# A change to a kernel

A Trainium2 kernel in raw Bass for eight cores. Each change is traced through the code before it is run; then its result is given, and at the end why.

## The inputs

From the reference program:

~~~python
kernel_name = 'mk_prb_d1_jaxref_2048_8f03e5'
def setup_inputs(seed: int = 0):
    np.random.seed(seed)
    _w = jnp.asarray
    def _L0_attn_setup():
        import jax, jax.numpy as jnp
        import numpy as np
        N_HEADS = 16
        D_HEAD = 128
        D_MODEL = 2048
        MAXLEN = 2048
        key = jax.random.key(seed)
        ks = jax.random.split(key, 9)
        b, t = (2, 2048)
        hd = N_HEADS * D_HEAD
        init = 0.02
        return {'x': jax.random.normal(ks[0], (b, t, D_MODEL), dtype=jnp.float32), 'Wq': jax.random.normal(ks[1], (D_MODEL, hd), dtype=jnp.float32) * init, 'bq': jnp.zeros((hd,), dtype=jnp.float32), 'Wk': jax.random.normal(ks[2], (D_MODEL, hd), dtype=jnp.float32) * init, 'bk': jnp.zeros((hd,), dtype=jnp.float32), 'Wv': jax.random.normal(ks[3], (D_MODEL, hd), dtype=jnp.float32) * init, 'bv': jnp.zeros((hd,), dtype=jnp.float32), 'Wo': jax.random.normal(ks[4], (hd, D_MODEL), dtype=jnp.float32) * init, 'bo': jnp.zeros((D_MODEL,), dtype=jnp.float32)}
    _L0_attn_in = _L0_attn_setup()
    def _L0_ffn_setup():
        import jax, jax.numpy as jnp
        import numpy as np
        GROUP_SIZE = 64
        def ternary_quant(w_fp32, g=GROUP_SIZE):
            w = w_fp32.astype(jnp.bfloat16)
            w_g = w.reshape(-1, g)
            scale = jnp.clip(jnp.mean(jnp.abs(w_g), axis=-1, keepdims=True), 1e-08, None)
            q = jnp.clip(jnp.round(w_g / scale), -1, 1)
            w_hat = (q * scale).reshape(w.shape)
            return w + jax.lax.stop_gradient(w_hat - w)
        def rms_norm(x):
            eps = jnp.finfo(x.dtype).eps.astype(jnp.float32)
            xf = x.astype(jnp.float32)
            inv = jax.lax.rsqrt(jnp.mean(xf * xf, axis=-1, keepdims=True) + eps)
            return (xf * inv).astype(x.dtype)
        key = jax.random.key(seed)
        k1, k2, k3 = jax.random.split(key, 3)
        B, S, D = (2, 2048, 2048)
        H = 4 * D
        x = jax.random.normal(k1, (B, S, D), dtype=jnp.float32).astype(jnp.bfloat16)
        w_gate_up = jax.random.normal(k2, (2 * H, D), dtype=jnp.float32) * 0.02
        w_proj = jax.random.normal(k3, (D, H), dtype=jnp.float32) * 0.02
        return {'x': x, 'w_gate_up': w_gate_up, 'w_proj': w_proj}
    _L0_ffn_in = _L0_ffn_setup()
    _d = {
        "L0_attn_x": _L0_attn_in["x"],
        "L0_attn_Wq": _L0_attn_in["Wq"],
        "L0_attn_bq": _L0_attn_in["bq"],
        "L0_attn_Wk": _L0_attn_in["Wk"],
        "L0_attn_bk": _L0_attn_in["bk"],
        "L0_attn_Wv": _L0_attn_in["Wv"],
        "L0_attn_bv": _L0_attn_in["bv"],
        "L0_attn_Wo": _L0_attn_in["Wo"],
        "L0_attn_bo": _L0_attn_in["bo"],
        "L0_ffn_w_gate_up": _L0_ffn_in["w_gate_up"],
        "L0_ffn_w_proj": _L0_ffn_in["w_proj"],
    }
    _x0 = _d["L0_attn_x"]
    _d["L0_attn_x"] = jax.random.normal(jax.random.fold_in(jax.random.key(seed), 1), (4, 2048, 2048), dtype=_x0.dtype)
    del _x0
    return _d
~~~

## The kernel

This version passes the check below. Parts that the changes do not touch are left out, as marked.

~~~python
import numpy as np
import ml_dtypes
import concourse.bass as bass
import concourse.mybir as mybir
from concourse.bass_utils import run_bass_kernel_spmd
BF = ml_dtypes.bfloat16
F32 = mybir.dt.float32
BF16 = mybir.dt.bfloat16
U32 = mybir.dt.uint32
AF = mybir.ActivationFunctionType
AL = mybir.AluOpType
AX = mybir.AxisListType
T = 2048
TQ = 1024
D = 2048
NH = 16
NC_ = 16
FFH = 8192
EPS_LN = 1e-5
EPS_RMS = float(np.finfo(np.float32).eps)
SCL = float(1.0 / np.float32(np.sqrt(np.float64(128))))
BIG = 1.0e30
NGU = 64
NDN = 32
NPR = NGU + NDN
HEAD4 = (("S", 0), ("S", 1), ("S", 2), ("F", 0), ("S", 3), ("S", 4), ("F", 1), ("B", 0),
         ("S", 5), ("F", 2), ("S", 6), ("S", 7), ("A", 0), ("F", 3))
HEAD8 = (("S", 0), ("S", 1), ("F", 0), ("S", 2), ("S", 3), ("F", 1), ("F", 2), ("S", 4), ("F", 3),
         ("B", 0), ("S", 5), ("F", 4), ("S", 6), ("F", 5), ("S", 7), ("F", 6), ("A", 0), ("F", 7))
def pieces(i):
    n = 256 * (i + 1)
    return [n] if i < 4 else [1024, n - 1024]
PIECE0 = [0, 1, 2, 3, 4, 6, 8, 10, 12]
def proj_units():
    units = []
    for b in range(16):
        units += [("V", 0, b), ("V", 1, b)]
    for cc in range(16):
        units += [("Q", cc, 0), ("Q", cc, 1)]
    units += [("K", 0, t) for t in range(4)]
    fills = []
    for h in range(NH):
        k = [("K", h + 1, t) for t in range(4)] if h + 1 < NH else []
        g = {1: 2, 2: 3}.get(h // 4)
        v = [("V", g, 4 * (h % 4) + t) for t in range(4)] if g else []
        f = [u for pair in zip(k, v) for u in pair] if k and v and h % 4 else k + v
        fills.append((len(units), f))
        units += f
    return units, fills
UNITS, FILLS = proj_units()
UNIT_AT = {u: n for n, u in enumerate(UNITS)}
def head_items(h):
    n = len(FILLS[h][1])
    return [x for x in (HEAD8 if n > 4 else HEAD4) if x[0] != "F" or x[1] < n]
def build_nc():
    nc = bass.Bass("TRN2", target_bir_lowering=False, dynamic_dma_scratch_size=8192)
    def din(name, shape, dt=F32):
        return nc.dram_tensor(name, shape, dt, kind="ExternalInput").ap()
# ... lines 59 to 62 left out
    wv_d = din("wv_p", [4, 128, 16 * 512])
    wo_d = din("wo_p", [16, 128, D])
    wf_d = din("wf_p", [NPR, 128, 4096])
    bias_d = din("bias_p", [128, 64])
    mask_d = din("mask_p", [128, 256])
    on4_d = din("on4", [128, 128], BF16)
    out_d = nc.dram_tensor("out", [16, 128, TQ], F32, kind="ExternalOutput").ap()
    acc_d = nc.dram_tensor("accd", [16, 128, TQ], F32, kind="Internal").ap()
    SB = nc.SBUF_PARTITION_SIZE_BYTES
    BASE = 8192 + 512
    KB = 1024
    def at(name, cols, dt, o):
        n = cols * (2 if dt == BF16 else 4)
        assert o >= BASE and o + n <= SB, (name, o, n)
        return nc.alloc_sbuf_tensor_at(name, [128, cols], dt, offset=o)
    o = BASE
    bias = at("bias", 64, F32, o); o += 256
    mask = at("mask", 256, F32, o); o += KB
    on4 = at("on4s", 128, BF16, o); o += 256
    onf = at("onf", 128, F32, o); o += 512
    bqs = at("bqs", 16, F32, o); o += 64
    st = [at("st%d" % i, 24, F32, o + 128 * i) for i in range(2)]; o += 256
    sm = [at("sm%d" % i, 8, F32, o + 32 * i) for i in range(4)]; o += 128
    C2 = o
    silu = [at("silu%d" % i, 512, F32, o + 2 * KB * i) for i in range(2)]; o += 4 * KB
    hsq = at("hsq", 512, F32, o); o += 2 * KB
    acc = at("acc", 1024, F32, o); o += 4 * KB
    gs = at("gs", 256, F32, o); o += KB
    ghi = at("ghi", 256, BF16, o); o += 512
    glo = at("glo", 256, BF16, o); o += 512
    sc = [at("sc%d" % i, 256, BF16, o + 512 * i) for i in range(2)]; o += KB
    RW = o
    w = [at("w%d" % i, 4096, BF16, RW + 8 * KB * i) for i in range(4)]
    a2 = at("a2", 4096, BF16, RW + 32 * KB)
    XO = RW + 40 * KB
    XT = [at("XT_own", 16 * TQ, BF16, XO)]
    HO = XO + 32 * KB
    assert HO + 128 * KB <= SB, (HO, SB)
    Hb = at("Hb", 64 * TQ, BF16, HO)
    V = [at("V%d" % i, 16 * 512, BF16, HO + 16 * KB * i) for i in range(2)]
    PTB = at("PTB", 16 * 512, BF16, HO + 32 * KB)
    WvB = at("WvB", 16 * 512, BF16, HO + 32 * KB)
    WvA = at("WvA", 16 * 512, BF16, HO + 48 * KB)
    XT.append(at("XT_oth", 16 * TQ, BF16, HO + 64 * KB))
    Qb = at("Qb", 16 * TQ, BF16, HO + 96 * KB)
    Xf = [at("Xf%d" % i, D, F32, HO + 96 * KB + 8 * KB * i) for i in range(3)]
    XN = [at("XN%d" % i, D, BF16, HO + 120 * KB + 4 * KB * i) for i in range(2)]
    KT = [at("KT%d" % i, T, BF16, C2 + 4 * KB * i) for i in range(2)]
    Ss = [at("Ss%d" % i, T, F32, RW + 8 * KB * i) for i in range(2)]
    Pb = [at("Pb%d" % i, T, BF16, RW + 16 * KB + 4 * KB * i) for i in range(2)]
    Wk = [at("Wk%d" % i, D, BF16, RW + 24 * KB + 4 * KB * i) for i in range(2)]
    PTA = at("PTA", 8 * 512, BF16, RW + 32 * KB)
    Wq = [at("Wq%d" % i, D, BF16, RW + 4 * KB * i) for i in range(6)]
# ... lines 116 to 121 left out
    PS = nc.alloc_psum_tensor("PS", [128, 4096], F32)
    def bank(n, lo=0, hi=512):
        return PS[:, n * 512 + lo:n * 512 + hi]
    names = ["cst", "misc", "dve", "x_ld0", "x_ld1", "x_ld2", "ln_var", "ln_std", "xn_done",
             "xt_st0", "xt_st1", "pu_mm", "pu_ev", "s_mm", "s_ev", "ex_done", "p_done",
             "pt_st0", "pt_st1", "pv_mm", "o_ev", "om_mm", "om_ev", "g_mm", "red", "hi_done",
             "lo_done", "sc_done", "abs_done", "qt_done", "pr_mm", "gu_mm", "silu_done", "h_done",
             "sq_done", "acc_done", "rms_mm", "rms_std", "inv_done", "dn_mm", "dn_ev",
             "wk_ld0", "wk_ld1", "wv2_ld", "wv3_ld"]
# ... lines 131 to 134 left out
    S = {n: nc.alloc_semaphore(n) for n in names}
    def w_stat(j, u, c):
        k = (u * 16 + c) * 128
        return w[j % 4][:, k:k + 128]
    def pe_unit(e, n):
        kind, a, b = UNITS[n]
        bk = 4 + n % 2
        if n >= 2:
            e.wait_ge(S["pu_ev"], n - 1)
        if kind == "V":
            if a < 2:
                e.wait_ge(S["xt_st%d" % (b % 2)], 16 * (b // 2 + 1))
            else:
                e.wait_ge(S["wv%d_ld" % a], 16)
            wv = WvB if a == 1 else WvA
            xt = XT[b % 2]
            for c in range(16):
                if a < 2 and b == 0 and c % 4 == 0:
                    e.wait_ge(S["wv%s_ld%d" % ("AB"[a], c // 4)], 16)
                ii = e.matmul(bank(bk), xt[:, c * TQ + (b // 2) * 128:c * TQ + (b // 2) * 128 + 128],
                              wv[:, c * 512:(c + 1) * 512], start=(c == 0), stop=(c == 15))
        elif kind == "Q":
            if b == 0:
                e.wait_ge(S["wq_ld%d" % (a % 6)], 16 * (a // 6 + 1))
            for c in range(16):
                mov = XT[b][:, c * TQ:(c + 1) * TQ].rearrange("p (k s) -> p k s", s=128)[:, :, 0:64]
                ii = e.matmul(bank(bk), Wq[a % 6][:, c * 128:(c + 1) * 128], mov,
                              start=(c == 0), stop=(c == 15))
        else:
            if b == 0:
                e.wait_ge(S["wk_ld%d" % (a % 2)], 16 * (a // 2 + 1))
            xt = XT[b // 2]
            for c in range(16):
                k = c * TQ + (b % 2) * 512
                ii = e.matmul(bank(bk), Wk[a % 2][:, c * 128:(c + 1) * 128], xt[:, k:k + 512],
                              start=(c == 0), stop=(c == 15))
        ii.then_inc(S["pu_mm"], 1)
    def pe_logits(e, h, i):
        kt = KT[h % 2]
        q = Qb[:, h * TQ + i * 128:h * TQ + i * 128 + 128]
        if i == 0:
            e.wait_ge(S["pu_ev"], UNIT_AT[("K", h, 3)] + 1)
        col = 0
        for k, n in enumerate(pieces(i)):
            m = 12 * h + PIECE0[i] + k
            if m >= 2:
                e.wait_ge(S["s_ev"], m - 1)
            for lo in range(0, n, 512):
                wd = min(512, n - lo)
                ii = e.matmul(bank(2 * (m % 2) + lo // 512, 0, wd), q,
                              kt[:, col:col + wd], start=True, stop=True)
                col += wd
            ii.then_inc(S["s_mm"], 1)
    def pe_pv(e, h, half):
        g = h // 4
        n = 4 * h + 2 * (half + 1)
        e.wait_ge(S["pu_ev"], UNIT_AT[("V", g, 15)] + 1)
        e.wait_ge(S["pt_st0"], 16 * n)
        e.wait_ge(S["pt_st1"], 16 * n)
        if h:
            e.wait_ge(S["o_ev"], 2 * h - 1 + half)
        last = 7 if half == 0 else 15
        pt = PTB if half else PTA
        for j in range(last + 1):
            i0 = max(0, j // 2 - 4 * half)
            ii = e.matmul(bank(6 + half, i0 * 128, 512),
                          V[g % 2][:, j * 512 + (h % 4) * 128:j * 512 + (h % 4) * 128 + 128],
                          pt[:, j * 512 + i0 * 128:(j + 1) * 512],
                          start=(j == 0), stop=(j == last))
        ii.then_inc(S["pv_mm"], 1)
    def pe_gsum(e, j):
        e.wait_ge(S["hi_done"], j + 1)
        if j >= 2:
            e.wait_ge(S["sc_done"], j - 1)
        e.matmul(bank(6 + j % 2, 0, 256), on4[:, :], ghi[:, :], start=True, stop=False)
        e.wait_ge(S["lo_done"], j + 1)
        e.matmul(bank(6 + j % 2, 0, 256), on4[:, :], glo[:, :], start=False,
                 stop=True).then_inc(S["g_mm"], 1)
    def pe_oproj(e, dd, half, h0, h1):
        for h in range(h0, h1):
            ii = e.matmul(bank(2 * (dd % 3) + half), Wo[dd % 3][:, h * 128:(h + 1) * 128],
                          Qb[:, h * TQ + half * 512:h * TQ + half * 512 + 512],
                          start=(h == 0), stop=(h == 15))
        return ii
    def pe_prog(e):
        for n in range(FILLS[0][0]):
            pe_unit(e, n)
        for h in range(NH):
            for kind, i in head_items(h):
                if kind == "S":
                    pe_logits(e, h, i)
                elif kind == "F":
                    pe_unit(e, FILLS[h][0] + i)
                elif kind == "A":
                    pe_pv(e, h, 0)
                elif h:
                    pe_pv(e, h - 1, 1)
        e.wait_ge(S["o_ev"], 30)
        e.wait_ge(S["pu_ev"], len(UNITS))
        for dd in (2, 0, 1):
            e.wait_ge(S["wo_ld%d" % dd], 16)
            if dd == 0:
                e.wait_ge(S["s_ev"], 12 * NH)
            for half in range(2):
                pe_oproj(e, dd, half, 0, 15)
        pe_pv(e, 15, 1)
        e.wait_ge(S["o_ev"], 32)
        for dd in range(16):
            if dd >= 3:
                e.wait_ge(S["wo_ld%d" % (dd % 3)], 16 * (dd // 3 + 1))
                e.wait_ge(S["om_ev"], 2 * (dd - 3) + 2)
            for half in range(2):
                pe_oproj(e, dd, half, 15 if dd < 3 else 0, 16).then_inc(S["om_mm"], 1)
            if dd == 8:
                pe_gsum(e, 0)
# ... lines 250 to 295 left out
    def act_unit(e, n):
        kind, a, b = UNITS[n]
        bk = 4 + n % 2
        e.wait_ge(S["pu_mm"], n + 1)
        if kind == "V":
            if a >= 2 and b == 0:
                e.wait_ge(S["pv_mm"], 8 * (a - 1))
            ii = e.activation(V[a % 2][:, b * 512:(b + 1) * 512], bank(bk), AF.Copy)
        elif kind == "Q":
            dst = Qb[:, :].rearrange("p (h i c r) -> p h i c r", h=16, i=8, c=16)[:, b::2, :, a, :]
            src = bank(bk).rearrange("p (k r i) -> p k i r", k=8, r=8)
            ii = e.activation(dst, src, AF.Identity, bias=bqs[:, a:a + 1], scale=-SCL)
        else:
            dst = KT[a % 2][:, :].rearrange("p (k s x) -> p k s x", s=2, x=128)
            dst = dst[:, 4 * (b % 2):4 * (b % 2) + 4, b // 2, :]
            src = bank(bk).rearrange("p (k x) -> p k x", x=128)
            ii = e.activation(dst, src, AF.Identity, bias=bias[:, 16 + a:17 + a])
        ii.then_inc(S["pu_ev"], 1)
    def act_std(e, b):
        e.wait_ge(S["ln_var"], b + 1)
        e.activation(sm[b % 2][:, 3:4], sm[b % 2][:, 2:3], AF.Sqrt).then_inc(S["ln_std"], 1)
    def act_exp(e, n):
        h, i = n // 8, n % 8
        nk = 256 * (i + 1)
        e.wait_ge(S["s_ev"], 12 * h + PIECE0[i + 1])
        e.activation(Ss[n % 2][:, 0:nk], Ss[n % 2][:, 0:nk], AF.Exp, bias=sm[n % 2][:, 4:5],
                     scale=-1.0, accum_out=sm[n % 2][:, 5:6]).then_inc(S["ex_done"], 1)
    def act_o(e, h, half):
        e.wait_ge(S["pv_mm"], 2 * h + half + 1)
        e.activation(Qb[:, h * TQ + half * 512:h * TQ + half * 512 + 512], bank(6 + half),
                     AF.Identity, bias=bias[:, 32 + h:33 + h]).then_inc(S["o_ev"], 1)
    def act_abs(e, j):
        e.wait_ge(S["w_ld%d" % (j % 4)], 16 * (j // 4 + 1))
        if j:
            e.wait_ge(S["qt_done"], j)
        e.activation(a2[:, :], w[j % 4][:, :], AF.Abs, scale=2.0).then_inc(S["abs_done"], 1)
    def act_hi(e, j):
        e.wait_ge(S["red"], j + 1)
        if j:
            e.wait_ge(S["g_mm"], j)
        e.activation(ghi[:, :], gs[:, :], AF.Copy).then_inc(S["hi_done"], 1)
    def act_silu(e, n):
        bk = 2 * ((n + 1) % 3)
# ... lines 339 to 342 left out
    def act_sq(e, n):
        j, half = n // 2, n % 2
        e.wait_ge(S["h_done"], n + 1)
        if n:
            e.wait_ge(S["acc_done"], n + 1)
        e.activation(hsq[:, :], Hb[:, j * TQ + half * 512:j * TQ + half * 512 + 512],
                     AF.Square).then_inc(S["sq_done"], 1)
    def act_prog(e):
        e.wait_ge(S["cst"], 48)
        e.activation(bqs[:, :], bias[:, 0:16], AF.Copy, scale=-SCL).then_inc(S["misc"], 1)
        e.wait_ge(S["misc"], 1)
        for b in range(4):
            act_std(e, b)
        for b in range(16):
            act_unit(e, 2 * b)
            act_unit(e, 2 * b + 1)
            if b + 4 < 16:
                act_std(e, b + 4)
        for n in range(32, FILLS[0][0]):
            act_unit(e, n)
        for h in range(NH):
            for kind, i in head_items(h):
                if kind == "S":
                    act_exp(e, 8 * h + i)
                elif kind == "F":
                    act_unit(e, FILLS[h][0] + i)
                elif kind == "A":
                    act_o(e, h, 0)
                elif h:
                    act_o(e, h - 1, 1)
        act_o(e, 15, 1)
        act_abs(e, 0)
        act_hi(e, 0)
        act_abs(e, 1)
        act_hi(e, 1)
        for j in range(NGU):
            if j:
                act_silu(e, 2 * j - 1)
            act_hi(e, j + 2)
            if j:
                act_sq(e, 2 * j - 1)
            act_silu(e, 2 * j)
            act_abs(e, j + 2)
            act_sq(e, 2 * j)
        act_silu(e, 2 * NGU - 1)
        act_hi(e, NGU + 2)
        act_sq(e, 2 * NGU - 1)
        act_abs(e, NGU + 2)
        e.wait_ge(S["rms_mm"], 1)
        e.wait_ge(S["dve"], dve_at["eps"])
        for half in range(2):
            ii = e.activation(inv[:, half * 512:(half + 1) * 512], bank(half), AF.Sqrt,
                              bias=sm[2][:, 0:1], scale=1.0 / FFH)
        ii.then_inc(S["rms_std"], 1)
        for j in range(NGU + 3, NPR):
            act_hi(e, j)
            act_abs(e, j)
    chain = [0]
    dve_at = {}
    def own(e, ii):
        ii.then_inc(S["dve"], 1)
        chain[0] += 1
        e.wait_ge(S["dve"], chain[0])
    def dve_ln(e, b):
        xf, s, m = Xf[b % 3], st[b % 2], sm[b % 2]
        e.wait_ge(S["x_ld%d" % (b % 3)], 16 * (b // 3 + 1))
        for k in range(4):
            ii = e.bn_stats(s[:, 6 * k:6 * k + 6], xf[:, k * 512:(k + 1) * 512])
        own(e, ii)
        if b >= 2:
            e.wait_ge(S["xn_done"], b - 1)
        own(e, e.bn_aggr(m[:, 0:2], s[:, :]))
        e.tensor_scalar(m[:, 2:3], m[:, 1:2], EPS_LN, None, AL.add).then_inc(S["ln_var"], 1)
        e.wait_ge(S["ln_std"], b + 1)
        own(e, e.reciprocal(m[:, 6:7], m[:, 3:4]))
        if b >= 2:
            e.wait_ge(S["xt_st%d" % (b % 2)], 16 * (b // 2))
        e.tensor_scalar(XN[b % 2][:, :], xf[:, :], m[:, 0:1], m[:, 6:7], AL.subtract,
                        AL.mult).then_inc(S["xn_done"], 1)
    def dve_evict(e, n):
        h, i = n // 8, n % 8
        s, m = Ss[n % 2], sm[n % 2]
        nk = 256 * (i + 1)
        ps = pieces(i)
        p0 = 12 * h + PIECE0[i]
        start = BIG
        col = 0
        if n >= 2:
            e.wait_ge(S["p_done"], n - 1)
        for k, c in enumerate(ps):
            src = 1024 * ((p0 + k) % 2)
            e.wait_ge(S["s_mm"], p0 + k + 1)
            lastp = k == len(ps) - 1
            c0 = c - 256 if lastp else c
            if lastp:
                ii = e.tensor_tensor(s[:, nk - 256:nk], PS[:, src + c0:src + c], mask[:, :],
                                     AL.add)
            if c0:
                ii = e.tensor_scalar(s[:, col:col + c0], PS[:, src:src + c0], 1.0, start,
                                     AL.mult, AL.min, accum_out=m[:, 6 + k:7 + k])
                start = m[:, 6 + k:7 + k]
            if lastp:
                own(e, ii)
                e.tensor_scalar(s[:, nk - 256:nk], s[:, nk - 256:nk], 1.0, start, AL.mult,
                                AL.min, accum_out=m[:, 4:5]).then_inc(S["s_ev"], 1)
            else:
                ii.then_inc(S["s_ev"], 1)
                e.wait_ge(S["s_ev"], p0 + k + 1)
            col += c
    def dve_norm(e, n):
        nk = 256 * (n % 8 + 1)
        m = sm[n % 2]
        e.wait_ge(S["ex_done"], n + 1)
        own(e, e.reciprocal(m[:, 3:4], m[:, 5:6]))
        if n >= 2:
            e.wait_ge(S["pt_st%d" % (n % 2)], 16 * (n // 2))
        e.tensor_scalar(Pb[n % 2][:, 0:nk], Ss[n % 2][:, 0:nk], m[:, 3:4], None,
                        AL.mult).then_inc(S["p_done"], 1)
    def dve_red(e, j):
        e.wait_ge(S["w_ld%d" % (j % 4)], 16 * (j // 4 + 1))
        if j:
            e.wait_ge(S["lo_done"], j)
            e.wait_ge(S["hi_done"], j)
        e.tensor_reduce(gs[:, :].rearrange("p (u m) -> p u m", u=2),
                        w[j % 4][:, :].rearrange("p (u c m) -> p u m c", u=2, c=16),
                        AX.X, AL.add, apply_absolute_value=True).then_inc(S["red"], 1)
    def dve_scale(e, j):
        e.wait_ge(S["g_mm"], j + 1)
# ... lines 471 to 490 left out
        j, half = n // 2, n % 2
        bk = 2 * ((n + 1) % 3)
# ... lines 493 to 499 left out
        half = n % 2
# ... lines 501 to 504 left out
    def dve_om(e, dd):
        for half in range(2):
            hs = slice(half * 512, (half + 1) * 512)
            e.wait_ge(S["om_mm"], 2 * dd + half + 1)
            if half == 0:
                e.wait_ge(S["xr_ld%d" % (dd % 2)], 16 * (dd // 2 + 1))
                if dd >= 2:
                    e.wait_ge(S["ev_st%d" % (dd % 2)], 16 * (dd // 2))
            e.scalar_tensor_tensor(ev[dd % 2][:, hs], bank(2 * (dd % 3) + half),
                                   bias[:, 48 + dd:49 + dd], xr[dd % 2][:, hs],
                                   AL.add, AL.add).then_inc(S["om_ev"], 1)
    def dve_out(e, dd):
        for half in range(2):
# ... lines 518 to 526 left out
            e.tensor_tensor(ost[dd % 3][:, hs], ost[dd % 3][:, hs], act_[dd % 3][:, hs],
                            AL.add).then_inc(S["dn_ev"], 1)
    def dve_prog(e):
        e.memset(onf[:, :], 1.0)
        own(e, e.memset(sm[2][:, 0:1], EPS_RMS))
        dve_at["eps"] = chain[0]
        e.wait_ge(S["cst"], 48)
        for b in range(16):
            dve_ln(e, b)
        for h in range(NH):
            for kind, i in head_items(h):
                if kind == "S":
                    n = 8 * h + i
                    dve_evict(e, n)
                    if n:
                        dve_norm(e, n - 1)
        dve_norm(e, 127)
        for dd in range(16):
            dve_om(e, dd)
            if dd == 4:
                e.memset(acc[:, :], 0.0).then_inc(S["acc_done"], 1)
                dve_red(e, 0)
            if dd == 8:
                dve_scale(e, 0)
                dve_quant(e, 0)
            if dd == 10:
                dve_red(e, 1)
            if dd == 13:
                dve_scale(e, 1)
        for j in range(NPR):
            if j + 2 < NPR:
                dve_red(e, j + 2)
            if 0 < j <= NGU:
                dve_h(e, 2 * j - 1)
            if j + 1 < NPR:
                dve_quant(e, j + 1)
            if 0 < j <= NGU:
                dve_acc(e, 2 * j - 1)
            if j + 2 < NPR:
                dve_scale(e, j + 2)
            if j < NGU:
                dve_h(e, 2 * j)
                dve_acc(e, 2 * j)
            if j == NGU:
                e.wait_ge(S["rms_std"], 1)
                e.reciprocal(inv[:, :], inv[:, :]).then_inc(S["inv_done"], 1)
            if j > NGU and (j - NGU) % 2 == 0:
                dve_out(e, (j - NGU) // 2 - 1)
        dve_out(e, 15)
    def pool_wk(e, h):
        if h >= 2:
            e.wait_ge(S["pu_mm"], UNIT_AT[("K", h - 2, 3)] + 1)
        e.dma_start(out=Wk[h % 2][:, :], in_=wk_d[h]).then_inc(S["wk_ld%d" % (h % 2)], 16)
    def pool_w(e, j):
        if j >= 4:
            e.wait_ge(S["gu_mm"] if j - 4 < NGU else S["dn_mm"],
                      2 * (j - 4) + 2 if j - 4 < NGU else j - 4 - NGU + 1)
        e.dma_start(out=w[j % 4][:, :].rearrange("p (u n) -> p u n", u=2),
                    in_=wf_d[j].rearrange("p (u n) -> p u n", u=2)).then_inc(
            S["w_ld%d" % (j % 4)], 16)
# ... lines 587 to 591 left out
    def pool_wv(e, tile, g, q, sem):
        e.dma_start(out=tile[:, q * 2048:(q + 1) * 2048],
                    in_=wv_d[g][:, q * 2048:(q + 1) * 2048]).then_inc(S[sem], 16)
    def pool_prog(e):
        for q in range(4):
            pool_wv(e, WvA, 0, q, "wvA_ld%d" % q)
        for q in range(4):
            pool_wv(e, WvB, 1, q, "wvB_ld%d" % q)
        for cc in range(16):
            if cc >= 6:
                e.wait_ge(S["pu_mm"], UNIT_AT[("Q", cc - 6, 1)] + 1)
            e.dma_start(out=Wq[cc % 6][:, :], in_=wq_d[cc]).then_inc(S["wq_ld%d" % (cc % 6)], 16)
        pool_wk(e, 0)
        pool_wk(e, 1)
        for h in range(NH):
            if h == 1:
                e.dma_start(out=WvA[:, :].rearrange("p (u n) -> p u n", u=4),
                            in_=wv_d[2].rearrange("p (u n) -> p u n", u=4)).then_inc(
                    S["wv2_ld"], 16)
            if h == 7:
                e.wait_ge(S["pu_mm"], UNIT_AT[("V", 2, 15)] + 1)
                e.dma_start(out=WvA[:, :].rearrange("p (u n) -> p u n", u=4),
                            in_=wv_d[3].rearrange("p (u n) -> p u n", u=4)).then_inc(
                    S["wv3_ld"], 16)
            if h + 2 < NH:
                pool_wk(e, h + 2)
        e.wait_ge(S["pu_mm"], len(UNITS))
        for dd in range(3):
            e.dma_start(out=Wo[dd][:, :], in_=wo_d[dd]).then_inc(S["wo_ld%d" % dd], 16)
        e.wait_ge(S["p_done"], 128)
        pool_w(e, 0)
        pool_w(e, 1)
        e.wait_ge(S["pt_st0"], 16 * 64)
        e.wait_ge(S["pt_st1"], 16 * 64)
        for dd in range(3, 16):
            e.wait_ge(S["om_mm"], 2 * (dd - 3) + 2)
            e.dma_start(out=Wo[dd % 3][:, :], in_=wo_d[dd]).then_inc(S["wo_ld%d" % (dd % 3)], 16)
            if dd == 8:
# ... lines 630 to 639 left out
    def sp_prog(e):
        e.dma_start(out=bias[:, :], in_=bias_d).then_inc(S["cst"], 16)
        e.dma_start(out=mask[:, :], in_=mask_d).then_inc(S["cst"], 16)
        e.dma_start(out=on4[:, :], in_=on4_d).then_inc(S["cst"], 16)
        for b in range(3):
            e.dma_start(out=Xf[b][:, :], in_=x_d[b]).then_inc(S["x_ld%d" % b], 16)
        for b in range(16):
# ... lines 647 to 652 left out
        for n in range(128):
            h, i = n // 8, n % 8
            half, k = i // 4, i % 4
            nb = 2 * (i + 1)
            e.wait_ge(S["p_done"], n + 1)
            if h and k == 0:
                e.wait_ge(S["pv_mm"], 2 * h - 1 + half)
            pt = (PTB if half else PTA)[:, :].rearrange("p (j q) -> p j q", q=512)
            e.dma_start(out=pt[:, 0:nb, k * 128:(k + 1) * 128], in_=Pb[n % 2][:, 0:nb * 128],
                        transpose=True).then_inc(S["pt_st%d" % (n % 2)], 16)
            if n == 124:
                e.wait_ge(S["pu_mm"], len(UNITS))
                for dd in range(2):
                    e.dma_start(out=xr[dd][:, :], in_=xt_d[dd]).then_inc(S["xr_ld%d" % dd], 16)
        for dd in range(16):
            e.wait_ge(S["om_ev"], 2 * dd + 2)
            e.dma_start(out=acc_d[dd], in_=ev[dd % 2][:, :]).then_inc(S["ev_st%d" % (dd % 2)], 16)
            if dd + 2 < 16:
# ... lines 671 to 688 left out
        def _(v):
            dve_prog(v)
        @block.tensor
        def _(t):
            pe_prog(t)
        @block.scalar
        def _(s):
            act_prog(s)
        @block.gpsimd
        def _(g):
            pool_prog(g)
        @block.sync
        def _(sy):
            sp_prog(sy)
    return nc
def offsets(half):
    c = np.arange(16).reshape(2, 8)
    c = c[::-1] if half else c
    return (16 * np.arange(8)[None, None, :] + c[:, :, None]).reshape(-1)
def host_prep(inputs):
    x = np.asarray(inputs["L0_attn_x"], np.float32)
    def rows(m):
        return np.asarray(m, np.float32).reshape(128, 16, -1)
    def tiles(m, order):
        t = m.reshape(128, 16, -1, 128)[:, :, order, :]
        return np.ascontiguousarray(t.transpose(2, 0, 1, 3)).reshape(len(order), 128, -1)
# ... lines 715 to 724 left out
    wf = np.concatenate([g, p], axis=0)
    bq = np.asarray(inputs["L0_attn_bq"], np.float32).reshape(16, 128)
    bk = np.asarray(inputs["L0_attn_bk"], np.float32).reshape(16, 128)
    bv = np.asarray(inputs["L0_attn_bv"], np.float32).reshape(16, 128)
    bo = np.asarray(inputs["L0_attn_bo"], np.float32).reshape(16, 128)
    on4 = np.kron(np.eye(32), np.ones((4, 4))).astype(BF)
    shared = {}
    for half in range(2):
# ... lines 733 to 735 left out
        later = off[None, :] > off[:, None]
        mask = np.zeros((128, 256), np.float32)
# ... lines 738 to 740 left out
        own = np.concatenate([128 * (2 * i + half) + off for i in range(8)])
        blocks = np.concatenate([128 * h + off for h in heads])
        shared[half] = ({
            "wq_p": tiles(wq, chunks), "wk_p": tiles(wk, heads),
            "wv_p": np.ascontiguousarray(v).reshape(4, 128, -1),
            "wo_p": np.ascontiguousarray(wo[heads].transpose(2, 1, 0, 3)).reshape(16, 128, -1),
            "wf_p": wf, "mask_p": mask, "on4": on4,
            "bias_p": np.ascontiguousarray(
                np.concatenate([bq[chunks], bk[heads], bv[heads], bo], axis=0).T),
        }, own, blocks)
    maps, owns = [], []
    for core in range(8):
        b, half = core // 2, core % 2
        m, own, blocks = shared[half]
# ... lines 755 to 770 left out
~~~

## The check

Each version is built for the chip and then run in the instruction-level simulator with its race detector on. The run must end, and the outputs must be finite and agree with the reference within bounds. A version can fail by a data race, a semaphore race, a deadlock, NaN or inf, wrong values, a read of memory that it has not written, or a refusal by the build. The simulator fills memory that was never written with NaN and refuses most reads of bytes that still belong to an earlier tile. The race detector takes semaphore waits and drains, with what follows from them, as order. Queue order serves between TensorE's matmuls and transposes, except in the row-tile case below; on another engine it does not order a compute instruction's write after an earlier compute instruction's read, whatever the distance. It also counts as data races, when nothing orders them, two engines on one PSUM bank and 32-partition quadrant, reads included; two matmuls from different row tiles of one tiling mode into one bank and quadrant; and two Pool instructions in which different Q7 cores both read or both write the same 16 partitions, the cores being counted from each operand's start partition. A wait on an engine's compute instruction covers its earlier compute instructions. Most reads of SBUF or PSUM bytes last written under another tensor's name are refused, padding included.

## Change 1, to the kernel above

~~~diff
--- before.py
+++ after.py
@@ -23,10 +23,7 @@
 NGU = 64
 NDN = 32
 NPR = NGU + NDN
-HEAD4 = (("S", 0), ("S", 1), ("S", 2), ("F", 0), ("S", 3), ("S", 4), ("F", 1), ("B", 0),
-         ("S", 5), ("F", 2), ("S", 6), ("S", 7), ("A", 0), ("F", 3))
-HEAD8 = (("S", 0), ("S", 1), ("F", 0), ("S", 2), ("S", 3), ("F", 1), ("F", 2), ("S", 4), ("F", 3),
-         ("B", 0), ("S", 5), ("F", 4), ("S", 6), ("F", 5), ("S", 7), ("F", 6), ("A", 0), ("F", 7))
+VFILL = (3, 3, 3, 3, 2, 2, 2, 3, 3, 3, 3, 2, 0, 0, 0, 0)
 def pieces(i):
     n = 256 * (i + 1)
     return [n] if i < 4 else [1024, n - 1024]
@@ -38,20 +35,35 @@
     for cc in range(16):
         units += [("Q", cc, 0), ("Q", cc, 1)]
     units += [("K", 0, t) for t in range(4)]
+    later = [("V", g, t) for g in (2, 3) for t in range(16)]
     fills = []
     for h in range(NH):
         k = [("K", h + 1, t) for t in range(4)] if h + 1 < NH else []
-        g = {1: 2, 2: 3}.get(h // 4)
-        v = [("V", g, 4 * (h % 4) + t) for t in range(4)] if g else []
-        f = [u for pair in zip(k, v) for u in pair] if k and v and h % 4 else k + v
+        v, later = later[:VFILL[h]], later[VFILL[h]:]
+        f = [u for pair in zip(k, v) for u in pair] + k[len(v):]
+        if h == 6:
+            f = k + v
         fills.append((len(units), f))
         units += f
     return units, fills
 UNITS, FILLS = proj_units()
 UNIT_AT = {u: n for n, u in enumerate(UNITS)}
 def head_items(h):
-    n = len(FILLS[h][1])
-    return [x for x in (HEAD8 if n > 4 else HEAD4) if x[0] != "F" or x[1] < n]
+    spread = [("F", u, x) for u in range(len(FILLS[h][1])) for x in range(2)]
+    slots = [("S", i, k) for i in range(8) for k in range(len(pieces(i)))]
+    cost = [pieces(i)[k] + 400 for _, i, k in slots]
+    out, done, put = [], 0, 0
+    for n, item in enumerate(slots):
+        out.append(item)
+        done += cost[n]
+        if n in (5, 6) and h:
+            out.append(("B", n - 5, 0))
+        while put < len(spread) * done // sum(cost):
+            out.append(spread[put])
+            put += 1
+        if n == 9:
+            out.append(("A", 0, 0))
+    return out
 def build_nc():
     nc = bass.Bass("TRN2", target_bir_lowering=False, dynamic_dma_scratch_size=8192)
     def din(name, shape, dt=F32):
@@ -64,7 +76,8 @@
     wo_d = din("wo_p", [16, 128, D])
     wf_d = din("wf_p", [NPR, 128, 4096])
     bias_d = din("bias_p", [128, 64])
-    mask_d = din("mask_p", [128, 256])
+    mask_d = din("mask_p", [128, 256], BF16)
+    ident_d = din("ident", [128, 128], BF16)
     on4_d = din("on4", [128, 128], BF16)
     out_d = nc.dram_tensor("out", [16, 128, TQ], F32, kind="ExternalOutput").ap()
     acc_d = nc.dram_tensor("accd", [16, 128, TQ], F32, kind="Internal").ap()
@@ -77,12 +90,13 @@
         return nc.alloc_sbuf_tensor_at(name, [128, cols], dt, offset=o)
     o = BASE
     bias = at("bias", 64, F32, o); o += 256
-    mask = at("mask", 256, F32, o); o += KB
+    mask = at("mask", 256, BF16, o); o += 512
+    ident = at("ident_s", 128, BF16, o); o += 256
     on4 = at("on4s", 128, BF16, o); o += 256
     onf = at("onf", 128, F32, o); o += 512
     bqs = at("bqs", 16, F32, o); o += 64
-    st = [at("st%d" % i, 24, F32, o + 128 * i) for i in range(2)]; o += 256
-    sm = [at("sm%d" % i, 8, F32, o + 32 * i) for i in range(4)]; o += 128
+    sm = [at("sm%d" % i, 12, F32, o + 48 * i) for i in range(4)]; o += 192
+    eps = at("eps", 4, F32, o); o += 16
     C2 = o
     silu = [at("silu%d" % i, 512, F32, o + 2 * KB * i) for i in range(2)]; o += 4 * KB
     hsq = at("hsq", 512, F32, o); o += 2 * KB
@@ -91,7 +105,9 @@
     ghi = at("ghi", 256, BF16, o); o += 512
     glo = at("glo", 256, BF16, o); o += 512
     sc = [at("sc%d" % i, 256, BF16, o + 512 * i) for i in range(2)]; o += KB
+    o = max(o, C2 + 13 * KB + 512)
     RW = o
+    st = [at("st%d" % i, 24, F32, RW + 32 * KB + 128 * i) for i in range(2)]
     w = [at("w%d" % i, 4096, BF16, RW + 8 * KB * i) for i in range(4)]
     a2 = at("a2", 4096, BF16, RW + 32 * KB)
     XO = RW + 40 * KB
@@ -108,8 +124,9 @@
     Xf = [at("Xf%d" % i, D, F32, HO + 96 * KB + 8 * KB * i) for i in range(3)]
     XN = [at("XN%d" % i, D, BF16, HO + 120 * KB + 4 * KB * i) for i in range(2)]
     KT = [at("KT%d" % i, T, BF16, C2 + 4 * KB * i) for i in range(2)]
-    Ss = [at("Ss%d" % i, T, F32, RW + 8 * KB * i) for i in range(2)]
-    Pb = [at("Pb%d" % i, T, BF16, RW + 16 * KB + 4 * KB * i) for i in range(2)]
+    V.append(at("V2", 16 * 512, BF16, RW))
+    Pb = [at("P%d" % i, 1280 + 256 * i, BF16,
+             [C2 + 8 * KB, C2 + 10 * KB + 512, RW + 16 * KB, RW + 20 * KB][i]) for i in range(4)]
     Wk = [at("Wk%d" % i, D, BF16, RW + 24 * KB + 4 * KB * i) for i in range(2)]
     PTA = at("PTA", 8 * 512, BF16, RW + 32 * KB)
     Wq = [at("Wq%d" % i, D, BF16, RW + 4 * KB * i) for i in range(6)]
@@ -123,8 +140,8 @@
     def bank(n, lo=0, hi=512):
         return PS[:, n * 512 + lo:n * 512 + hi]
     names = ["cst", "misc", "dve", "x_ld0", "x_ld1", "x_ld2", "ln_var", "ln_std", "xn_done",
-             "xt_st0", "xt_st1", "pu_mm", "pu_ev", "s_mm", "s_ev", "ex_done", "p_done",
-             "pt_st0", "pt_st1", "pv_mm", "o_ev", "om_mm", "om_ev", "g_mm", "red", "hi_done",
+             "xt_st0", "xt_st1", "pu_mm", "pu_ev", "s_mm", "mx_done", "ex_done", "p_done",
+             "pt_st0", "pt_st1", "pt_st2", "pt_st3", "pv_mm", "o_ev", "om_mm", "om_ev", "g_mm", "red", "hi_done",
              "lo_done", "sc_done", "abs_done", "qt_done", "pr_mm", "gu_mm", "silu_done", "h_done",
              "sq_done", "acc_done", "rms_mm", "rms_std", "inv_done", "dn_mm", "dn_ev",
              "wk_ld0", "wk_ld1", "wv2_ld", "wv3_ld"]
@@ -136,19 +153,19 @@
     def w_stat(j, u, c):
         k = (u * 16 + c) * 128
         return w[j % 4][:, k:k + 128]
-    def pe_unit(e, n):
+    def pe_unit(e, n, c0, c1):
         kind, a, b = UNITS[n]
         bk = 4 + n % 2
-        if n >= 2:
+        if c0 == 0 and n >= 2:
             e.wait_ge(S["pu_ev"], n - 1)
         if kind == "V":
             if a < 2:
                 e.wait_ge(S["xt_st%d" % (b % 2)], 16 * (b // 2 + 1))
-            else:
+            elif b == 0:
                 e.wait_ge(S["wv%d_ld" % a], 16)
             wv = WvB if a == 1 else WvA
             xt = XT[b % 2]
-            for c in range(16):
+            for c in range(c0, c1):
                 if a < 2 and b == 0 and c % 4 == 0:
                     e.wait_ge(S["wv%s_ld%d" % ("AB"[a], c // 4)], 16)
                 ii = e.matmul(bank(bk), xt[:, c * TQ + (b // 2) * 128:c * TQ + (b // 2) * 128 + 128],
@@ -156,52 +173,59 @@
         elif kind == "Q":
             if b == 0:
                 e.wait_ge(S["wq_ld%d" % (a % 6)], 16 * (a // 6 + 1))
-            for c in range(16):
+            for c in range(c0, c1):
                 mov = XT[b][:, c * TQ:(c + 1) * TQ].rearrange("p (k s) -> p k s", s=128)[:, :, 0:64]
                 ii = e.matmul(bank(bk), Wq[a % 6][:, c * 128:(c + 1) * 128], mov,
                               start=(c == 0), stop=(c == 15))
         else:
-            if b == 0:
+            if b == 0 and c0 == 0:
                 e.wait_ge(S["wk_ld%d" % (a % 2)], 16 * (a // 2 + 1))
             xt = XT[b // 2]
-            for c in range(16):
+            for c in range(c0, c1):
                 k = c * TQ + (b % 2) * 512
                 ii = e.matmul(bank(bk), Wk[a % 2][:, c * 128:(c + 1) * 128], xt[:, k:k + 512],
                               start=(c == 0), stop=(c == 15))
-        ii.then_inc(S["pu_mm"], 1)
-    def pe_logits(e, h, i):
+        if c1 == 16:
+            ii.then_inc(S["pu_mm"], 1)
+    def pe_logits(e, h, i, k):
         kt = KT[h % 2]
         q = Qb[:, h * TQ + i * 128:h * TQ + i * 128 + 128]
         if i == 0:
             e.wait_ge(S["pu_ev"], UNIT_AT[("K", h, 3)] + 1)
-        col = 0
-        for k, n in enumerate(pieces(i)):
-            m = 12 * h + PIECE0[i] + k
-            if m >= 2:
-                e.wait_ge(S["s_ev"], m - 1)
-            for lo in range(0, n, 512):
-                wd = min(512, n - lo)
-                ii = e.matmul(bank(2 * (m % 2) + lo // 512, 0, wd), q,
-                              kt[:, col:col + wd], start=True, stop=True)
-                col += wd
-            ii.then_inc(S["s_mm"], 1)
-    def pe_pv(e, h, half):
+        m = 12 * h + PIECE0[i] + k
+        b0 = 2 * (m % 2)
+        n = pieces(i)[k]
+        last = k == len(pieces(i)) - 1
+        if m >= 2:
+            e.wait_ge(S["ex_done"], m - 1)
+        for lo in range(0, n, 512):
+            wd = min(512, n - lo)
+            ii = e.matmul(bank(b0 + lo // 512, 0, wd), q,
+                          kt[:, 1024 * k + lo:1024 * k + lo + wd], start=True,
+                          stop=not (last and lo + wd == n))
+        if last:
+            lo = n - 256
+            ii = e.matmul(bank(b0 + lo // 512, lo % 512, lo % 512 + 256), ident[:, :], mask[:, :],
+                          start=False, stop=True)
+        ii.then_inc(S["s_mm"], 1)
+    def pe_pv(e, h, half, j0, j1):
         g = h // 4
-        n = 4 * h + 2 * (half + 1)
-        e.wait_ge(S["pu_ev"], UNIT_AT[("V", g, 15)] + 1)
-        e.wait_ge(S["pt_st0"], 16 * n)
-        e.wait_ge(S["pt_st1"], 16 * n)
-        if h:
-            e.wait_ge(S["o_ev"], 2 * h - 1 + half)
         last = 7 if half == 0 else 15
+        if j0 == 0:
+            e.wait_ge(S["pu_ev"], UNIT_AT[("V", g, 15)] + 1)
+            for x in range(4):
+                e.wait_ge(S["pt_st%d" % x], 16 * (2 * h + half + 1))
+            if h:
+                e.wait_ge(S["o_ev"], 2 * h - 1 + half)
         pt = PTB if half else PTA
-        for j in range(last + 1):
+        for j in range(j0, j1):
             i0 = max(0, j // 2 - 4 * half)
             ii = e.matmul(bank(6 + half, i0 * 128, 512),
-                          V[g % 2][:, j * 512 + (h % 4) * 128:j * 512 + (h % 4) * 128 + 128],
+                          V[g % 3][:, j * 512 + (h % 4) * 128:j * 512 + (h % 4) * 128 + 128],
                           pt[:, j * 512 + i0 * 128:(j + 1) * 512],
                           start=(j == 0), stop=(j == last))
-        ii.then_inc(S["pv_mm"], 1)
+        if j1 == last + 1:
+            ii.then_inc(S["pv_mm"], 1)
     def pe_gsum(e, j):
         e.wait_ge(S["hi_done"], j + 1)
         if j >= 2:
@@ -218,26 +242,26 @@
         return ii
     def pe_prog(e):
         for n in range(FILLS[0][0]):
-            pe_unit(e, n)
+            pe_unit(e, n, 0, 16)
         for h in range(NH):
-            for kind, i in head_items(h):
+            for kind, i, k in head_items(h):
                 if kind == "S":
-                    pe_logits(e, h, i)
+                    pe_logits(e, h, i, k)
                 elif kind == "F":
-                    pe_unit(e, FILLS[h][0] + i)
+                    pe_unit(e, FILLS[h][0] + i, 8 * k, 8 * k + 8)
                 elif kind == "A":
-                    pe_pv(e, h, 0)
-                elif h:
-                    pe_pv(e, h - 1, 1)
+                    pe_pv(e, h, 0, 0, 8)
+                else:
+                    pe_pv(e, h - 1, 1, 8 * i, 8 * i + 8)
         e.wait_ge(S["o_ev"], 30)
         e.wait_ge(S["pu_ev"], len(UNITS))
         for dd in (2, 0, 1):
             e.wait_ge(S["wo_ld%d" % dd], 16)
             if dd == 0:
-                e.wait_ge(S["s_ev"], 12 * NH)
+                e.wait_ge(S["ex_done"], 12 * NH)
             for half in range(2):
                 pe_oproj(e, dd, half, 0, 15)
-        pe_pv(e, 15, 1)
+        pe_pv(e, 15, 1, 0, 16)
         e.wait_ge(S["o_ev"], 32)
         for dd in range(16):
             if dd >= 3:
@@ -298,9 +322,9 @@
         bk = 4 + n % 2
         e.wait_ge(S["pu_mm"], n + 1)
         if kind == "V":
-            if a >= 2 and b == 0:
-                e.wait_ge(S["pv_mm"], 8 * (a - 1))
-            ii = e.activation(V[a % 2][:, b * 512:(b + 1) * 512], bank(bk), AF.Copy)
+            if a == 3 and b == 0:
+                e.wait_ge(S["pv_mm"], 8)
+            ii = e.activation(V[a % 3][:, b * 512:(b + 1) * 512], bank(bk), AF.Copy)
         elif kind == "Q":
             dst = Qb[:, :].rearrange("p (h i c r) -> p h i c r", h=16, i=8, c=16)[:, b::2, :, a, :]
             src = bank(bk).rearrange("p (k r i) -> p k i r", k=8, r=8)
@@ -314,12 +338,19 @@
     def act_std(e, b):
         e.wait_ge(S["ln_var"], b + 1)
         e.activation(sm[b % 2][:, 3:4], sm[b % 2][:, 2:3], AF.Sqrt).then_inc(S["ln_std"], 1)
-    def act_exp(e, n):
-        h, i = n // 8, n % 8
-        nk = 256 * (i + 1)
-        e.wait_ge(S["s_ev"], 12 * h + PIECE0[i + 1])
-        e.activation(Ss[n % 2][:, 0:nk], Ss[n % 2][:, 0:nk], AF.Exp, bias=sm[n % 2][:, 4:5],
-                     scale=-1.0, accum_out=sm[n % 2][:, 5:6]).then_inc(S["ex_done"], 1)
+    def act_exp(e, h, i, k):
+        n = 8 * h + i
+        p = 12 * h + PIECE0[i] + k
+        c, m = pieces(i)[k], sm[n % 4]
+        if k == 0 and n >= 4:
+            e.wait_ge(S["pt_st%d" % (n % 4)], 16 * (n // 4))
+        e.wait_ge(S["mx_done"], p + 1)
+        if k:
+            e.activation(m[:, 5:6], m[:, 0:1], AF.Exp, bias=m[:, 2:3], scale=-1.0)
+        e.activation(Pb[n % 4][:, 1024 * k:1024 * k + c],
+                     PS[:, 1024 * (p % 2):1024 * (p % 2) + c], AF.Exp,
+                     bias=m[:, 2 * k:2 * k + 1], scale=-1.0,
+                     accum_out=m[:, 3 + k:4 + k]).then_inc(S["ex_done"], 1)
     def act_o(e, h, half):
         e.wait_ge(S["pv_mm"], 2 * h + half + 1)
         e.activation(Qb[:, h * TQ + half * 512:h * TQ + half * 512 + 512], bank(6 + half),
@@ -348,7 +379,7 @@
         e.activation(hsq[:, :], Hb[:, j * TQ + half * 512:j * TQ + half * 512 + 512],
                      AF.Square).then_inc(S["sq_done"], 1)
     def act_prog(e):
-        e.wait_ge(S["cst"], 48)
+        e.wait_ge(S["cst"], 64)
         e.activation(bqs[:, :], bias[:, 0:16], AF.Copy, scale=-SCL).then_inc(S["misc"], 1)
         e.wait_ge(S["misc"], 1)
         for b in range(4):
@@ -361,14 +392,15 @@
         for n in range(32, FILLS[0][0]):
             act_unit(e, n)
         for h in range(NH):
-            for kind, i in head_items(h):
+            for kind, i, k in head_items(h):
                 if kind == "S":
-                    act_exp(e, 8 * h + i)
+                    act_exp(e, h, i, k)
                 elif kind == "F":
-                    act_unit(e, FILLS[h][0] + i)
+                    if k:
+                        act_unit(e, FILLS[h][0] + i)
                 elif kind == "A":
                     act_o(e, h, 0)
-                elif h:
+                elif i:
                     act_o(e, h - 1, 1)
         act_o(e, 15, 1)
         act_abs(e, 0)
@@ -392,7 +424,7 @@
         e.wait_ge(S["dve"], dve_at["eps"])
         for half in range(2):
             ii = e.activation(inv[:, half * 512:(half + 1) * 512], bank(half), AF.Sqrt,
-                              bias=sm[2][:, 0:1], scale=1.0 / FFH)
+                              bias=eps[:, 0:1], scale=1.0 / FFH)
         ii.then_inc(S["rms_std"], 1)
         for j in range(NGU + 3, NPR):
             act_hi(e, j)
@@ -419,45 +451,35 @@
             e.wait_ge(S["xt_st%d" % (b % 2)], 16 * (b // 2))
         e.tensor_scalar(XN[b % 2][:, :], xf[:, :], m[:, 0:1], m[:, 6:7], AL.subtract,
                         AL.mult).then_inc(S["xn_done"], 1)
-    def dve_evict(e, n):
+    def dve_min(e, h, i, k):
+        n = 8 * h + i
+        p = 12 * h + PIECE0[i] + k
+        m = sm[n % 4]
+        if k == 0 and n >= 4:
+            e.wait_ge(S["p_done"], n - 3)
+        e.wait_ge(S["s_mm"], p + 1)
+        ii = e.tensor_reduce(m[:, k:k + 1], PS[:, 1024 * (p % 2):1024 * (p % 2) + pieces(i)[k]],
+                             AX.X, AL.min)
+        if k:
+            own(e, ii)
+            ii = e.tensor_tensor(m[:, 2:3], m[:, 0:1], m[:, 1:2], AL.min)
+        ii.then_inc(S["mx_done"], 1)
+    def dve_norm(e, n):
         h, i = n // 8, n % 8
-        s, m = Ss[n % 2], sm[n % 2]
-        nk = 256 * (i + 1)
-        ps = pieces(i)
-        p0 = 12 * h + PIECE0[i]
-        start = BIG
-        col = 0
-        if n >= 2:
-            e.wait_ge(S["p_done"], n - 1)
-        for k, c in enumerate(ps):
-            src = 1024 * ((p0 + k) % 2)
-            e.wait_ge(S["s_mm"], p0 + k + 1)
-            lastp = k == len(ps) - 1
-            c0 = c - 256 if lastp else c
-            if lastp:
-                ii = e.tensor_tensor(s[:, nk - 256:nk], PS[:, src + c0:src + c], mask[:, :],
-                                     AL.add)
-            if c0:
-                ii = e.tensor_scalar(s[:, col:col + c0], PS[:, src:src + c0], 1.0, start,
-                                     AL.mult, AL.min, accum_out=m[:, 6 + k:7 + k])
-                start = m[:, 6 + k:7 + k]
-            if lastp:
-                own(e, ii)
-                e.tensor_scalar(s[:, nk - 256:nk], s[:, nk - 256:nk], 1.0, start, AL.mult,
-                                AL.min, accum_out=m[:, 4:5]).then_inc(S["s_ev"], 1)
-            else:
-                ii.then_inc(S["s_ev"], 1)
-                e.wait_ge(S["s_ev"], p0 + k + 1)
-            col += c
-    def dve_norm(e, n):
-        nk = 256 * (n % 8 + 1)
-        m = sm[n % 2]
-        e.wait_ge(S["ex_done"], n + 1)
-        own(e, e.reciprocal(m[:, 3:4], m[:, 5:6]))
-        if n >= 2:
-            e.wait_ge(S["pt_st%d" % (n % 2)], 16 * (n // 2))
-        e.tensor_scalar(Pb[n % 2][:, 0:nk], Ss[n % 2][:, 0:nk], m[:, 3:4], None,
-                        AL.mult).then_inc(S["p_done"], 1)
+        nk, m, pb = 256 * (i + 1), sm[n % 4], Pb[n % 4]
+        e.wait_ge(S["ex_done"], 12 * h + PIECE0[i + 1])
+        if i < 4:
+            own(e, e.reciprocal(m[:, 7:8], m[:, 3:4]))
+            e.tensor_scalar(pb[:, 0:nk], pb[:, 0:nk], m[:, 7:8], None, AL.mult).then_inc(
+                S["p_done"], 1)
+        else:
+            own(e, e.scalar_tensor_tensor(m[:, 6:7], m[:, 3:4], m[:, 5:6], m[:, 4:5], AL.mult,
+                                          AL.add))
+            own(e, e.reciprocal(m[:, 7:8], m[:, 6:7]))
+            own(e, e.tensor_tensor(m[:, 8:9], m[:, 7:8], m[:, 5:6], AL.mult))
+            e.tensor_scalar(pb[:, 1024:nk], pb[:, 1024:nk], m[:, 7:8], None, AL.mult)
+            e.tensor_scalar(pb[:, 0:1024], pb[:, 0:1024], m[:, 8:9], None, AL.mult).then_inc(
+                S["p_done"], 1)
     def dve_red(e, j):
         e.wait_ge(S["w_ld%d" % (j % 4)], 16 * (j // 4 + 1))
         if j:
@@ -528,18 +550,17 @@
                             AL.add).then_inc(S["dn_ev"], 1)
     def dve_prog(e):
         e.memset(onf[:, :], 1.0)
-        own(e, e.memset(sm[2][:, 0:1], EPS_RMS))
+        own(e, e.memset(eps[:, 0:1], EPS_RMS))
         dve_at["eps"] = chain[0]
-        e.wait_ge(S["cst"], 48)
+        e.wait_ge(S["cst"], 64)
         for b in range(16):
             dve_ln(e, b)
         for h in range(NH):
-            for kind, i in head_items(h):
+            for kind, i, k in head_items(h):
                 if kind == "S":
-                    n = 8 * h + i
-                    dve_evict(e, n)
-                    if n:
-                        dve_norm(e, n - 1)
+                    dve_min(e, h, i, k)
+                    if k == 0 and (h or i):
+                        dve_norm(e, 8 * h + i - 1)
         dve_norm(e, 127)
         for dd in range(16):
             dve_om(e, dd)
@@ -598,17 +619,18 @@
         for q in range(4):
             pool_wv(e, WvB, 1, q, "wvB_ld%d" % q)
         for cc in range(16):
+            if cc == 10:
+                e.wait_ge(S["pu_mm"], 32)
+                e.dma_start(out=WvA[:, :].rearrange("p (u n) -> p u n", u=4),
+                            in_=wv_d[2].rearrange("p (u n) -> p u n", u=4)).then_inc(
+                    S["wv2_ld"], 16)
             if cc >= 6:
                 e.wait_ge(S["pu_mm"], UNIT_AT[("Q", cc - 6, 1)] + 1)
             e.dma_start(out=Wq[cc % 6][:, :], in_=wq_d[cc]).then_inc(S["wq_ld%d" % (cc % 6)], 16)
         pool_wk(e, 0)
         pool_wk(e, 1)
         for h in range(NH):
-            if h == 1:
-                e.dma_start(out=WvA[:, :].rearrange("p (u n) -> p u n", u=4),
-                            in_=wv_d[2].rearrange("p (u n) -> p u n", u=4)).then_inc(
-                    S["wv2_ld"], 16)
-            if h == 7:
+            if h == 4:
                 e.wait_ge(S["pu_mm"], UNIT_AT[("V", 2, 15)] + 1)
                 e.dma_start(out=WvA[:, :].rearrange("p (u n) -> p u n", u=4),
                             in_=wv_d[3].rearrange("p (u n) -> p u n", u=4)).then_inc(
@@ -621,8 +643,8 @@
         e.wait_ge(S["p_done"], 128)
         pool_w(e, 0)
         pool_w(e, 1)
-        e.wait_ge(S["pt_st0"], 16 * 64)
-        e.wait_ge(S["pt_st1"], 16 * 64)
+        for x in range(4):
+            e.wait_ge(S["pt_st%d" % x], 16 * 32)
         for dd in range(3, 16):
             e.wait_ge(S["om_mm"], 2 * (dd - 3) + 2)
             e.dma_start(out=Wo[dd % 3][:, :], in_=wo_d[dd]).then_inc(S["wo_ld%d" % (dd % 3)], 16)
@@ -640,6 +662,7 @@
     def sp_prog(e):
         e.dma_start(out=bias[:, :], in_=bias_d).then_inc(S["cst"], 16)
         e.dma_start(out=mask[:, :], in_=mask_d).then_inc(S["cst"], 16)
+        e.dma_start(out=ident[:, :], in_=ident_d).then_inc(S["cst"], 16)
         e.dma_start(out=on4[:, :], in_=on4_d).then_inc(S["cst"], 16)
         for b in range(3):
             e.dma_start(out=Xf[b][:, :], in_=x_d[b]).then_inc(S["x_ld%d" % b], 16)
@@ -658,8 +681,8 @@
             if h and k == 0:
                 e.wait_ge(S["pv_mm"], 2 * h - 1 + half)
             pt = (PTB if half else PTA)[:, :].rearrange("p (j q) -> p j q", q=512)
-            e.dma_start(out=pt[:, 0:nb, k * 128:(k + 1) * 128], in_=Pb[n % 2][:, 0:nb * 128],
-                        transpose=True).then_inc(S["pt_st%d" % (n % 2)], 16)
+            e.dma_start(out=pt[:, 0:nb, k * 128:(k + 1) * 128], in_=Pb[n % 4][:, 0:nb * 128],
+                        transpose=True).then_inc(S["pt_st%d" % (n % 4)], 16)
             if n == 124:
                 e.wait_ge(S["pu_mm"], len(UNITS))
                 for dd in range(2):
@@ -744,7 +767,8 @@
             "wq_p": tiles(wq, chunks), "wk_p": tiles(wk, heads),
             "wv_p": np.ascontiguousarray(v).reshape(4, 128, -1),
             "wo_p": np.ascontiguousarray(wo[heads].transpose(2, 1, 0, 3)).reshape(16, 128, -1),
-            "wf_p": wf, "mask_p": mask, "on4": on4,
+            "wf_p": wf, "mask_p": mask.astype(BF), "ident": np.eye(128).astype(BF),
+            "on4": on4,
             "bias_p": np.ascontiguousarray(
                 np.concatenate([bq[chunks], bk[heads], bv[heads], bo], axis=0).T),
         }, own, blocks)
~~~

### Trace

1. Hunks in order.
- `VFILL`, `proj_units`, `head_items`: V groups 2 and 3 are spread over heads 0 to 11, and items become triples.
- `mask_d` becomes bf16 and `ident_d` is new.
- Constants: mask shrinks, `ident` and `eps` are added, `sm` grows to 12 columns, `st` moves to RW + 32 KB.
- `o = max(o, C2 + 13 * KB + 512)` moves RW.
- `Ss` goes, `V2` is placed at RW, and four `Pb` are placed, two of them in the C2 region.
- Semaphores: `s_ev` goes; `mx_done`, `pt_st2` and `pt_st3` arrive.
- `pe_unit`, `pe_logits`, `pe_pv` are split; the mask is added by a matmul; `ex_done` gates banks 0 to 3.
- `act_exp` reads PSUM; `dve_min` replaces `dve_evict`; `dve_norm` works in place.
- `cst` goes from 48 to 64; wv2 and wv3 load earlier; SP uses four `Pb` slots; host arrays gain `ident`.

2. Fills. VFILL is 3,3,3,3,2,2 for heads 0 to 5, which is 16 units, so group 2 ends with head 5. Then 2,3,3,3,3,2 for heads 6 to 11 gives group 3. Head 8 needs group 2 and head 12 needs group 3, and `pe_pv` waits `UNIT_AT[("V", g, 15)] + 1` for each. Group 3 goes to V[0]. Its first write waits `pv_mm` 8, meaning heads 0 to 3, whose last PV is in head 4, before head 6. No cycle and no overwrite.

3. V2 at RW covers Wq[0..3]. Does a Q matmul still read them? ACT writes V2 after `pu_mm` n+1 for a unit in head 0, and every Q unit precedes it on PE, so the wait covers those reads. Later w[0] and w[1] overwrite V2. `pool_w(e, 0)` follows `p_done` 128, which through `ex_done`, `mx_done` and `s_mm` 192 comes after PV(11,1). Ordered.

4. Pb sizes. Slot 0 serves i = 0 and 4, at most 1280 columns; slots 1, 2 and 3 need 1536, 1792 and 2048. These match `1280 + 256 * i`. Pb[0] spans C2+8192 to C2+10752 and Pb[1] spans C2+10752 to C2+13824, which is C2 + 13.5 KB, hence the `max`. KT ends at C2+8192. The late tenants of those bytes are acc, gs, ghi, glo and sc. acc is written after `dve_om(4)`, which waits `om_mm`; PE sent that after `pe_pv(15,1)` waited all four `pt_st` at 32. So the transposes have finished reading.

5. RW moved and there is a limit: `assert HO + 128 * KB <= SB`. Is there room? The old total first, in bytes.
- Constants: 256 + 1024 + 256 + 512 + 64 + 256 + 128 = 2496, so C2 = 8704 + 2496 = 11200.
- Then 4096 + 2048 + 4096 + 1024 + 512 + 512 + 1024 = 13312, RW = 24512.
- HO = RW + 72 KB = 24512 + 73728 = 98240, and HO + 131072 = 229312.
The Trainium skill's SBUF page gives 224 KiB active per partition, 229376 bytes. The old version fits with 64 bytes to spare.

6. The new total.
- bias 256, mask 512 (768), ident 256 (1024), on4 256 (1280), onf 512 (1792), bqs 64 (1856), sm 4 × 48 = 192 (2048), eps 16 (2064). `st` no longer adds.
- C2 = 8704 + 2064 = 10768.
- Through sc, o = 10768 + 13312 = 24080; the max takes 10768 + 13824 = 24592, so RW = 24592.
- XO = 24592 + 40960 = 65552; HO = 65552 + 32768 = 98320.
- HO + 131072 = 229392.
That is 16 bytes above 229376. Without eps the sum is exactly 229376, so the eps line alone crosses the limit. The assert would stop the build, as would the placement of Xf, XN or Hb: XN[1] ends at HO + 128 KB.

7. Could `SB` be larger than 229376? The name `nc.SBUF_PARTITION_SIZE_BYTES` is not defined in the printed code. The same page also lists a 256 KiB address stride, but the bytes above the active size are unbacked. The old layout stops 64 bytes below 224 KiB and the scratch is cut to 8192, which fits a limit of 229376. The remaining doubt is only which of the two the name holds.

8. Remaining places, in case the assert holds. Logits: for i = 2, n = 768, the mask matmul goes to bank b0+1 columns 0 to 256, just written with start=True, so it adds. For i = 7, k = 1, n = 1024, columns 256 to 512 of the second bank. PE reuses a bank pair after `ex_done` m-1, and ACT's exp followed `mx_done`, so the DVE read is covered too.

9. Scalars. `m[:, 5:6]` is written by ACT before the k = 1 exp that increments `ex_done`; DVE waits that count. `m[:, 0:1]` is rewritten four tiles later, after `p_done` n-3, which follows that exp. `scalar_tensor_tensor` on three `[128,1]` SBUF operands starts them all at partition 0. Each chained DVE read passes through `own`.

10. Deadlock. In head h, PE's B half waits `pt_st` 16·2h, the transposes of head h-1. Norm 8h-1 runs after `dve_min(h,0,0)`, before slot 5. Transpose 8h needs `pv_mm` 2h-1, sent in head h-1; 8h+4 needs 2h, the B itself. Exp 8h+4 needs only transpose 8h; exp 8h+8 comes after B. Pool's wait for `pu_mm` 32 at cc = 10 follows all the loads of V groups 0 and 1. The chain advances. The omitted parts of `pe_prog`, `sp_prog`, `pool_prog` and `host_prep` are not judged.

11. Weighing. Dataflow shows no fault in the printed lines. The layout total, 229392 against 229376, is met first, at build time on every run, unless `SB` is the address stride. The forecast is a refusal by the build for lack of space.

Verdict before the run: the build refuses it (chance of passing: 12 in 100).

### Result

The version was refused by the build.

~~~text
AssertionError: SBUF tensor sm1_50 offset=10608 not aligned to 32
  line 790, in kernel: nc = build_nc()
  line 98, in build_nc: sm = [at("sm%d" % i, 12, F32, o + 48 * i) for i in range(4)]; o += 192
  line 90, in at: return nc.alloc_sbuf_tensor_at(name, [128, cols], dt, offset=o)
~~~

## Why change 1 failed

Another version passed the same check. Against the failing version:

~~~diff
--- before.py
+++ after.py
@@ -95,8 +95,8 @@
     on4 = at("on4s", 128, BF16, o); o += 256
     onf = at("onf", 128, F32, o); o += 512
     bqs = at("bqs", 16, F32, o); o += 64
-    sm = [at("sm%d" % i, 12, F32, o + 48 * i) for i in range(4)]; o += 192
-    eps = at("eps", 4, F32, o); o += 16
+    sm = [at("sm%d" % i, 8, F32, o + 32 * i) for i in range(4)]; o += 128
+    eps = at("eps", 8, F32, o); o += 32
     C2 = o
     silu = [at("silu%d" % i, 512, F32, o + 2 * KB * i) for i in range(2)]; o += 4 * KB
     hsq = at("hsq", 512, F32, o); o += 2 * KB
@@ -476,9 +476,9 @@
             own(e, e.scalar_tensor_tensor(m[:, 6:7], m[:, 3:4], m[:, 5:6], m[:, 4:5], AL.mult,
                                           AL.add))
             own(e, e.reciprocal(m[:, 7:8], m[:, 6:7]))
-            own(e, e.tensor_tensor(m[:, 8:9], m[:, 7:8], m[:, 5:6], AL.mult))
+            own(e, e.tensor_tensor(m[:, 1:2], m[:, 7:8], m[:, 5:6], AL.mult))
             e.tensor_scalar(pb[:, 1024:nk], pb[:, 1024:nk], m[:, 7:8], None, AL.mult)
-            e.tensor_scalar(pb[:, 0:1024], pb[:, 0:1024], m[:, 8:9], None, AL.mult).then_inc(
+            e.tensor_scalar(pb[:, 0:1024], pb[:, 0:1024], m[:, 1:2], None, AL.mult).then_inc(
                 S["p_done"], 1)
     def dve_red(e, j):
         e.wait_ge(S["w_ld%d" % (j % 4)], 16 * (j // 4 + 1))
@@ -630,7 +630,7 @@
         pool_wk(e, 0)
         pool_wk(e, 1)
         for h in range(NH):
-            if h == 4:
+            if h == 6:
                 e.wait_ge(S["pu_mm"], UNIT_AT[("V", 2, 15)] + 1)
                 e.dma_start(out=WvA[:, :].rearrange("p (u n) -> p u n", u=4),
                             in_=wv_d[3].rearrange("p (u n) -> p u n", u=4)).then_inc(
~~~

The allocator asserts that an SBUF tensor's offset is a multiple of 32. That rule comes from the message; the skill's SBUF page asks only element alignment of operands.

Change 1 widened the scalar tiles: `sm = [at("sm%d" % i, 12, F32, o + 48 * i) for i in range(4)]`. Adding from `BASE` 8704: bias 256, mask 512, ident 256, on4 256, onf 512, bqs 64 give 10560 for `sm0`, which is 330 × 32. `sm1` then falls at 10608, which is 331.5 × 32, the offset in the message. `sm3` at 10704 and `C2` at 10768 would be off by 16 too.

In the first kernel the stride was `32 * i` from 11072 (346 × 32), so every `sm` tile was aligned.

The repair returns to `at("sm%d" % i, 8, F32, o + 32 * i)` and makes `eps` 32 bytes, so `C2` is 10720, or 335 × 32. With eight columns `m[:, 8:9]` no longer exists, so the product moves to `m[:, 1:2]`. Column 1's last reader is the `AL.min` that precedes `mx_done`, so it is free. This cures the fault.

On a chip. The build refuses this version, so no program exists and nothing reaches a chip.

The trace in hindsight. Right outcome by a wrong cause: steps 5, 6 and 11 rest on space, and alignment was never checked.

Step 11, "is met first", is false: `sm1` at 10608 stops the build before the `HO` assert. Step 6's total, 229392, is right, but "the placement of Xf" is not: Xf[2] ends at HO + 120 KB.

Steps 2 ("No cycle") and 10 ("The chain advances") are false. At `if h == 4:` Pool waits for V(2,15), placed in head 5 after K(6,0), whose weights come from the `pool_wk(e, h + 2)` behind that wait. Step 11's "Dataflow shows no fault in the printed lines" is false for the same reason. That deadlock is not run, as the build stops first; the passing version's `if h == 6:` removes it, since the Wk load for head 6 is then issued before the wait.

Step 7's doubt about `SB` stays open. The passing total is 229344, so the overflow suspected against 229376 is absent there.

To carry over. When a change alters the width or stride of tiles placed at hand-computed SBUF offsets, compute each tile's offset modulo 32 as well as the total.
